# A change to a kernel

A Trainium2 kernel in raw Bass. Each change is traced through the code before it is run; then its result is given, and at the end why.

## The inputs

From the reference program:

~~~python
kernel_name = 'mk_seq_preln_d1_jaxref_r4_a8d051'
~~~

The reference program's inputs, by name, type and shape:

~~~text
L0_attn_x: float32 [4, 2048, 256]
L0_attn_ln_g: float32 [256]
L0_attn_ln_b: float32 [256]
L0_attn_h1_w1: float32 [256, 1024]
L0_attn_h1_b1: float32 [1024]
L0_attn_h1_w2: float32 [1024, 256]
L0_attn_h1_b2: float32 [256]
L0_attn_h2_w1: float32 [256, 1024]
L0_attn_h2_b1: float32 [1024]
L0_attn_h2_w2: float32 [1024, 256]
L0_attn_h2_b2: float32 [256]
L0_attn_fm_w1: float32 [256, 1024]
L0_attn_fm_b1: float32 [1024]
L0_attn_fm_w2: float32 [1024, 256]
L0_attn_fm_b2: float32 [256]
L0_ffn_routing_W: float32 [8, 256]
L0_ffn_expert_bias: float32 [8]
L0_ffn_sW1: float32 [256, 128]
L0_ffn_sb1: float32 [128]
L0_ffn_sW2: float32 [128, 256]
L0_ffn_sb2: float32 [256]
L0_ffn_rW1: float32 [8, 256, 128]
L0_ffn_rb1: float32 [8, 128]
L0_ffn_rW2: float32 [8, 128, 256]
L0_ffn_rb2: float32 [8, 256]
~~~

## The kernel

This version passes the check below. Parts that the changes do not touch are left out, as marked.

~~~python
from contextlib import ExitStack
import concourse.bass as bass
from concourse import mybir
F32 = mybir.dt.float32
F32R = mybir.dt.float32r
U32 = mybir.dt.uint32
ALU = mybir.AluOpType
ACT = mybir.ActivationFunctionType
P = 128
TOKENS_PER_BLOCK = 512
TILES = TOKENS_PER_BLOCK // P
CHUNK_TILES = 2
CHUNKS = TILES // CHUNK_TILES
EPS = 1e-5
def bass_preln_layer(nc, x, ln_g, ln_b, h1_w1, h1_b1, h1_w2, h1_b2, h2_w1, h2_b1, h2_w2, h2_b2,
                     fm_w1, fm_b1, fm_w2, fm_b2, routing_W, expert_bias, sW1, sb1, sW2, sb2,
                     rW1, rb1, rW2, rb2, out):
    batches, seq, D = x.shape
    DI = h1_w1.shape[1]
    NBLK = batches * seq // TOKENS_PER_BLOCK
    BLOCKS_PER_BATCH = seq // TOKENS_PER_BLOCK
    KD = D // P
    NH = DI // P
    EXPERTS = routing_W.shape[0]
    UNITS = EXPERTS + 1
# ... lines 26 to 29 left out
    x2_dram = nc.dram_tensor("x2_between_phases", (P, NBLK * TILES, D), F32, kind="Internal").ap()
    KB = 1024
    base = ((nc.sbuf_base + 31) // 32) * 32
    class Region:
        def __init__(self, at):
            self.at = at
        def put(self, name, shape, dt=F32):
            t = nc.alloc_sbuf_tensor_at(name, shape, dt, offset=self.at)
            n = 4
            for s in shape[1:]:
                n *= s
            self.at += (n + 31) // 32 * 32
            assert self.at <= nc.sbuf_usable_end, (name, self.at)
            return t
    with ExitStack() as ctx:
        def sem(name):
            return ctx.enter_context(nc.semaphore(name))
# ... lines 47 to 49 left out
        C_HALF, C_QUARTER, C_INVN, C_EPS, C_NEGHALF = (consts[:, j, :] for j in range(5))
# ... lines 51 to 53 left out
        ROW = dict(h2_b1=0, h1_b1=NH, fm_b1=2 * NH, h2_b2=3 * NH, h1_b2=3 * NH + KD, rb1=3 * NH + 2 * KD)
        ROW["sb1"] = ROW["rb1"] + EXPERTS
        ROW["routing"] = ROW["sb1"] + 1
        NROWS = ROW["routing"] + KD * EXPERTS
        cols = common.put("cols", [P, NROWS])
        def col(name, k=0):
            return cols[:, ROW[name] + k:ROW[name] + k + 1]
        phase_base = common.at
        r1 = Region(phase_base)
        W = {}
# ... lines 64 to 71 left out
        QT = [qreg.put(f"QT_{p_}", [P, KD, T4], F32R) for p_ in ("hi", "lo")]
        ntok = [r1.put(f"ntok_{p_}", [P, TILES, D], F32R) for p_ in ("hi", "lo")]
        KT = [r1.put(f"KT_{p_}", [P, KD, T4], F32R) for p_ in ("hi", "lo")]
# ... lines 75 to 86 left out
        G = [r1.put(f"G_{p_}", [P, 3, T4], F32R) for p_ in ("hi", "lo")]
# ... lines 88 to 90 left out
        SP_ = [r1.put(f"S_{p_}", [P, CHUNKS, 384], F32R) for p_ in ("hi", "lo")]
# ... lines 92 to 125 left out
        H = [r3.put(f"H_{p_}", [P, 3, T4], F32R) for p_ in ("hi", "lo")]
# ... lines 127 to 150 left out
        XT = [XT0, XT1]
        cfT = [cfT0, cfT1]
        bank = [ctx.enter_context(nc.psum_tensor(f"bank{j}", [P, 512], F32)) for j in range(8)]
        upB, A, B, M = bank[0:2], bank[2:4], bank[4:6], bank[6:8]
        up3, CB, Y, M1 = bank[0:3], bank[3:5], bank[5:7], bank[7]
        def tok2(b):
            return b[:, :].rearrange("p (t d) -> p t d", t=2)
# ... lines 158 to 169 left out
        def mm(o, lhsT, rhs, start=False, stop=False):
            return nc.tensor.matmul(o, lhsT, rhs, start=start, stop=stop, skip_group_check=True)
        def mm3(o, w, v, ws, vs, start=False, stop=False):
            mm(o, w[1][ws], v[0][vs], start=start)
            mm(o, w[0][ws], v[1][vs])
            return mm(o, w[0][ws], v[0][vs], stop=stop)
        HU = 2 * NH
        FU = 3 * NH
        def unit_base(i):
            return 0 if isinstance(i, int) and i == 0 else i * FU - NH
        def off(i):
            return 0 if isinstance(i, int) and i == 0 else 1
        MLP = ("h2", "h1", "fm")
        B1 = ("h2_b1", "h1_b1", "fm_b1")
        LAG = 3
        routing_cols = cols[:, ROW["routing"]:NROWS].rearrange("p (k e) -> p k e", k=KD)
        W2 = {(mlp, w): (W[mlp, w, "hi"], W[mlp, w, "lo"]) for mlp in MLP for w in (1, 2)}
        def zero_or_state(i):
            if isinstance(i, int):
                return 0 if i % BLOCKS_PER_BATCH == 0 else 1
            return (((i % BLOCKS_PER_BATCH) + 3) >> 2).with_bounds(min_val=0, max_val=1)
        def one(i):
            return bass.ds(i, 1) if not isinstance(i, int) else slice(i, i + 1)
        def par(i):
            return one(i % 2)
        BIAS_LO = 32
        ROUTE = 18
        LAST = UNITS - LAG
        def at_parity(q, even, odd):
            return m[odd] if q else m[even]
        def routing_bank(b, j):
            return A[j] if is_first(b) else M1
        def x2_of(b):
            slot = b % 4
            return x2[:, one(slot if isinstance(b, int) else slot.with_bounds(min_val=0, max_val=3)), :, :]\
                .rearrange("p o t d -> p (o t) d")
        def pairs(eng, body):
            body(0, 0, 2)
            with eng.Fori(0, NBLK // 2 - 2) as j:
                body(2 * j + 1, 1, 2)
                body(2 * j + 2, 0, 2)
            for b in range(NBLK - 3, NBLK):
                body(b, b % 2, min(2, NBLK - 1 - b))
        def is_first(b):
            return isinstance(b, int) and b == 0
        def half_count(b, q):
            return (b - q) // 2 + 1 if isinstance(b, int) else ((b - q) >> 1) + 1
        with nc.Block() as block:
            @block.sync
            def _(sp):
                def load(b, q):
                    sp.dma_start(x2_of(b), x2_dram[:, bass.ds(b * TILES, TILES), :])\
                      .then_inc(at_parity(q, "m_ldx_even", "m_ldx_odd"), 16)
                def store(b, q):
                    sp.wait_ge(m["m_yout"], 2 * (b + 1))
                    sp.wait_ge(m["m_whi"], 1)
                    sp.dma_start(out_tok[:, bass.ds(b * TILES, TILES), :], y[q][:, :, :])\
                      .then_inc(at_parity(q, "m_out_even", "m_out_odd"), 16)
                def store_then_load(b, q):
                    store(b, q)
                    load(b + 3, 1 - q)
# ... lines 231 to 245 left out
                def load_x(i):
                    sp.wait_ge(s["x_used"], i)
                    sp.wait_ge(s["x_used"], 1)
                    sp.dma_start(xin[:, :, :], x_tok[:, bass.ds(i * TILES, TILES), :]).then_inc(s["ld_x"], 16)
                def store_x2(i):
                    sp.wait_ge(s["x2_ready"], 2 * (i + 1) + 2)
                    sp.wait_ge(s["x2_ready"], 1)
                    sp.dma_start(x2_dram[:, bass.ds(i * TILES, TILES), :],
                                 resid[:, par(i), :, :].rearrange("p o t d -> p (o t) d")).then_inc(s["fb2_st_x2"], 16)
                load_x(1)
                with sp.Fori(1, NBLK - 1) as i:
                    load_x(i + 1)
                    store_x2(i - 1)
                sp.wait_ge(s["down_done"], unit_base(NBLK - 1) + HU)
                for k in range(KD):
                    sp.dma_start(e1_32[:, k, 0:EXPERTS, :], rW1[:, k * P:(k + 1) * P, :].rearrange("e p h -> p e h"))\
# ... lines 262 to 290 left out
            def _(pool):
# ... lines 292 to 304 left out
                def rstd(st, w, stat_sem, stat_count, done, done_before):
# ... lines 306 to 312 left out
                    for o, a, b, op in ((w[0], w[2], C_HALF, ALU.mult), (w[5], w[3], w[3], ALU.mult),
# ... lines 314 to 318 left out
                        k += 1
                def x2_rstd(b):
                    rstd(stats2, lnw2, m["m_stats"], TILES * (b + 1), m["m_rstd"], 10 * b)
                def act_pow(b):
                    pool.wait_ge(m["m_r"], ROUTE * b + 13)
                    g.tensor_tensor(rt[:, 8, :, :], rt[:, 6, :, :], half8[:, :, :], ALU.pow).then_inc(m["m_act"], 1)
                gB3 = gB[:, :].unsqueeze(1).to_broadcast([P, TILES, D])
                bB3 = bB[:, :].unsqueeze(1).to_broadcast([P, TILES, D])
                def norm_n(i):
                    rstd(stats, lnw, s["a_stats"], 8 * i + 4, s["a_rstd"], 20 * i)
                    rstd(stats, lnw, s["a_stats"], 8 * i + 8, s["a_rstd"], 20 * i + 10)
                    if isinstance(i, int) and i == 0:
                        return
                    pool.wait_ge(s["a_norm"], 2 * TILES * (i + 1))
                    g.tensor_tensor(n32[:, :, :], n32[:, :, :], gB3, ALU.mult).then_inc(s["a_out"], 1)
                    pool.wait_ge(s["a_out"], 2 * i + 1)
                    g.tensor_tensor(n32[:, :, :], n32[:, :, :], bB3, ALU.add).then_inc(s["a_out"], 1)
                def norm_t(i):
                    rstd(stats, lnw, s["e_stats"], 8 * i + 4, s["e_rstd"], 20 * i)
                    rstd(stats, lnw, s["e_stats"], 8 * i + 8, s["e_rstd"], 20 * i + 10)
                    if isinstance(i, int) and i == NBLK - 1:
                        return
                    pool.wait_ge(s["e_norm"], 2 * TILES * (i + 1))
                    g.tensor_tensor(work[:, :, :], work[:, :, :], gB3, ALU.mult).then_inc(s["e_out"], 1)
                    pool.wait_ge(s["e_out"], 2 * i + 1)
                    g.tensor_tensor(work[:, :, :], work[:, :, :], bB3, ALU.add).then_inc(s["e_out"], 1)
# ... lines 345 to 348 left out
                with pool.Fori(1, NBLK - 1) as i:
                    norm_n(i + 1)
                    norm_t(i)
                pool.wait_ge(s["down_done"], unit_base(NBLK - 1) + HU)
                g.memset(bias32[:, :], 0.0).then_inc(m["m_pool"], 1)
                g.memset(sel[:, :, :].bitcast(F32), 0.0).then_inc(m["m_pool"], 1)
# ... lines 355 to 357 left out
                for half in range(2):
                    pool.wait_ge(m["m_pool"], 3 + EXPERTS + half)
                    g.affine_select(out=sel[:, :, :], in_=sel[:, :, :].bitcast(F32), compare_op=ALU.not_equal,
                                    fill=1.0, base=-EXPERTS * half, pattern=[[-1, EXPERTS], [0, P]],
                                    channel_multiplier=1).then_inc(m["m_pool"], 1)
                pool.wait_ge(s["delta_ready"], 2 * NBLK)
                g.memset(cfx[:, :, :], 0.0).then_inc(m["m_pool"], 1)
                pool.wait_ge(m["m_pool"], 14)
                for r in (0, BIAS_LO):
                    g.memset(cfx[:, :, r + 2 * EXPERTS:r + 2 * EXPERTS + 1], 1.0).then_inc(m["m_pool"], 1)
                norm_t(NBLK - 1)
                x2_rstd(0)
                act_pow(0)
                x2_rstd(1)
                def turn(b, q, ahead):
                    if ahead >= 1:
                        act_pow(b + 1)
                    if ahead >= 2:
                        x2_rstd(b + 2)
                pairs(pool, turn)
            @block.scalar
            def _(act):
                a = nc.scalar
                def hi_weights(key):
                    act.wait_ge(s[f"ld_{key[0]}w{key[1]}"], 16)
                    if key == ("fm", 1):
                        act.wait_ge(s["w_lo"], 4)
                    a.copy(W[key[0], key[1], "hi"][:, :, :], stage[key][:, :, :]).then_inc(s["w_hi"], 1)
                def unit(i, u, j, ht, slot_off, between=None):
                    U = unit_base(i) + u
                    slot = (slot_off + u) % 3
                    known_first = isinstance(i, int) and i == 0
                    act.wait_ge(s["up_ready"], U + 1)
                    if not (known_first and u < 3):
# ... lines 392 to 400 left out
                def hi_T(dst, banks, ps, hi, before):
                    for k in range(KD):
                        act.wait_ge(s[ps], before + k + 1)
                        a.copy(dst[0][:, k, :], banks[k][:, :]).then_inc(s[hi], 1)
                def nT_hi(i):
                    hi_T(nT, A, "nT_ps", "nT_hi", 2 * i)
                    a.copy(ntok[0][:, :, :], n32[:, :, :]).then_inc(s["ntok_hi"], 1)
                def state_hi(c, i):
                    if c == 0:
                        if not (isinstance(i, int) and i == 0):
                            act.wait_ge(s["state_add"], 2 * i)
                            act.wait_ge(s["qs_done"], 2 * i - 1)
                        src = state[:, one(zero_or_state(i)), :]
                    else:
                        act.wait_ge(s["state_add"], 2 * i + 1)
                        if not (isinstance(i, int) and i == 0):
                            act.wait_ge(s["qs_done"], 2 * i)
                        src = state[:, 1:2, :]
                    a.copy(St[c][0][:, :], src.rearrange("p o n -> p (o n)")).then_inc(s["state_hi"], 1)
                def next_units(i):
                    for u in range(LAG):
                        unit(i, u, 0, u, off(i))
                def h_part(i):
                    first = isinstance(i, int) and i == 0
                    for u in range(LAG, HU):
                        unit(i, u, u // NH, u % NH, off(i))
                        if u == 9 and not first:
                            hi_T(n2T, M, "n2T_ps", "n2T_hi", 2 * (i - 1))
                        if first and u in (8, 9):
                            hi_weights(("fm", u - 7))
                        if u == 10:
                            for f in range(KD):
                                if f == 0:
                                    act.wait_ge(s["k_ready"], i + 1)
                                else:
                                    act.wait_ge(s["down_done"], unit_base(i) + NH)
                                a.activation(KT32[:, f, :], A[f][:, :], ACT.Identity,
                                             bias=col("h2_b2", f)).then_inc(s["k_f32"], 1)
                                a.activation(KT[0][:, f, :], A[f][:, :], ACT.Identity,
                                             bias=col("h2_b2", f)).then_inc(s["k_hi"], 1)
                        if u == 13:
                            if first:
                                act.wait_ge(s["w_lo"], 6)
                            for h in range(2):
                                act.wait_ge(s["ktok_ps"], 2 * i + h + 1)
                                a.copy(Ktok[0][:, 2 * h:2 * h + 2, :], tok2(M[h])).then_inc(s["ktok_hi"], 1)
                def fm_units(i, lo_, hi_, base):
                    for v_ in range(lo_, hi_):
                        q_first = (lambda: QT_hi(i, 0)) if base == HU and v_ == LAG - 1 else None
                        unit(i, base + v_, 2, v_, 1, q_first)
                def QT_hi(i, f):
                    if f == 0:
                        act.wait_ge(s["q_ready"], i + 1)
                    else:
                        act.wait_ge(s["down_done"], unit_base(i) + HU)
                    a.activation(QT[0][:, f, :], B[f][:, :], ACT.Identity,
                                 bias=col("h1_b2", f)).then_inc(s["q_hi"], 1)
                def attention(i, last):
                    if isinstance(i, int) and i == 0:
                        QT_hi(i, 0)
                    QT_hi(i, 1)
# ... lines 462 to 470 left out
                    if not last:
                        nT_hi(i + 1)
                def XT_hi(b, q, k):
                    act.wait_ge(m["m_T_ps"], 2 * b + k + 1)
                    a.copy(XT[q][0][:, k, :], routing_bank(b, k)[:, :]).then_inc(m["m_T_hi"], 1)
                def softplus_tables(b):
                    a.preload_act_table_set("natural_log_exp_and_others")
                    act.wait_ge(m["m_r"], ROUTE * b + 4)
                    a.activation(rt[:, 3, :, :], rt[:, 2, :, :], ACT.Exp, scale=-1.0).then_inc(m["m_exp"], 1)
                    act.wait_ge(m["m_r"], ROUTE * b + 5)
                    a.activation(rt[:, 5, :, :], rt[:, 4, :, :], ACT.Ln).then_inc(m["m_ln"], 1)
                def cfT_out(b, q):
                    act.wait_ge(m["m_cfT_ps"], b + 1)
                    a.copy(cfT[q][:, :], routing_bank(b, 1)[:, :]).then_inc(m["m_cfT"], 1)
# ... lines 485 to 512 left out
                act.wait_ge(m["m_out_odd"], 16)
                act.wait_ge(m["m_out_even"], 16)
                a.copy(eW1[0][:, :, :, :], e1_32[:, :, :, :]).then_inc(m["m_whi"], 1)
                a.copy(eW2[0][:, :, :], e2_32[:, :, :]).then_inc(m["m_whi"], 1)
                a.copy(biasR[:, :], bias32[:, :]).then_inc(m["m_whi"], 1)
                hi_T(n2T, M, "n2T_ps", "n2T_hi", 2 * last)
                fm_units(NBLK, 0, 2, 0)
                for k in range(KD):
                    XT_hi(0, 0, k)
                fm_units(NBLK, 2, 4, 0)
                softplus_tables(0)
                fm_units(NBLK, 4, NH, 0)
                def turn(b, q, ahead):
                    first = is_first(b)
                    late = 2 * int(first)
                    cfT_out(b, q)
                    for u in range(UNITS):
                        U = UNITS * b + u
                        slot, two = u % 3, (q + u) % 2
                        bias = col("rb1", u) if u < EXPERTS else col("sb1")
                        act.wait_ge(m["m_up"], U + 1)
                        if not (first and u < 2):
                            act.wait_ge(m["m_split"], U - 1)
                        a.activation(s32[:, two, :], up3[slot][:, :], ACT.Silu, bias=bias).then_inc(m["m_silu"], 1)
                        if not (first and u < 3):
                            act.wait_ge(m["m_down"], U - 2)
                        if u < EXPERTS:
                            act.wait_ge(m["m_mult"], EXPERTS * b + u + 1)
                            a.copy(H[0][:, slot, :], h32[:, two, :]).then_inc(m["m_hhi"], 1)
                        else:
                            a.activation(H[0][:, slot, :], up3[slot][:, :], ACT.Silu, bias=bias)\
                             .then_inc(m["m_hhi"], 1)
                        if ahead >= 1:
                            if u - late in (0, 1):
                                XT_hi(b + 1, 1 - q, u - late)
                            if u - late == 2:
                                softplus_tables(b + 1)
                pairs(act, turn)
            @block.vector
            def _(dve):
                v = nc.vector
                def lo(dst, src, hi):
                    return v.tensor_tensor(dst, src, hi.bitcast(F32), ALU.subtract)
                def lo_weights(key, before):
                    dve.wait_ge(s["w_hi"], before + 1)
                    lo(W[key[0], key[1], "lo"][:, :, :], stage[key][:, :, :],
                       W[key[0], key[1], "hi"][:, :, :]).then_inc(s["w_lo"], 1)
                def lo_T(dst, banks, hi, lo_, before):
                    for k in range(KD):
                        dve.wait_ge(s[hi], before + k + 1)
                        lo(dst[1][:, k, :], banks[k][:, :], dst[0][:, k, :]).then_inc(s[lo_], 1)
                def nT_lo(i):
                    lo_T(nT, A, "nT_hi", "nT_lo", 2 * i)
                    dve.wait_ge(s["ntok_hi"], i + 1)
                    lo(ntok[1][:, :, :], n32[:, :, :], ntok[0][:, :, :]).then_inc(s["ntok_lo"], 1)
                def row_stats(buf, done):
                    for t in range(TILES):
                        v.bn_stats(stats[:, t, :], buf[:, t, :]).then_inc(done, 1)
                def normalise(dst, src, done):
                    for t in range(TILES):
                        v.tensor_scalar(dst[:, t, :], src[:, t, :], lnw[:, 0, t:t + 1], lnw[:, 1, t:t + 1],
                                        ALU.subtract, ALU.mult).then_inc(done, 1)
                def scale_shift(buf, at_sem, at_count, norm_sem, norm_count, done, done_before):
                    dve.wait_ge(at_sem, at_count)
                    dve.wait_ge(norm_sem, norm_count)
                    v.tensor_tensor(buf[:, :, :], buf[:, :, :], gB[:, :].unsqueeze(1).to_broadcast([P, TILES, D]),
                                    ALU.mult).then_inc(done, 1)
                    dve.wait_ge(done, done_before + 1)
                    v.tensor_tensor(buf[:, :, :], buf[:, :, :], bB[:, :].unsqueeze(1).to_broadcast([P, TILES, D]),
                                    ALU.add).then_inc(done, 1)
                def xa_of(i):
                    return xa[:, par(i), :, :].rearrange("p o t d -> p (o t) d")
                def resid_of(i):
                    return resid[:, par(i), :, :].rearrange("p o t d -> p (o t) d")
                def a_step(i, step):
                    if step == 0:
                        dve.wait_ge(s["ld_x"], 16 * (i + 1))
                        row_stats(xin, s["a_stats"])
                    elif step == 1:
                        dve.wait_ge(s["a_rstd"], 20 * i + 10)
                        normalise(xa_of(i), xin, s["a_norm"])
                    elif step == 2:
                        dve.wait_ge(s["a_norm"], 2 * TILES * i + TILES)
                        v.tensor_copy(touch1[:, :], lnw[:, 0, :])
                        row_stats(xa_of(i), s["a_stats"])
                    else:
                        dve.wait_ge(s["a_rstd"], 20 * i + 20)
                        normalise(n32, xa_of(i), s["a_norm"])
                def residual(i):
                    dve.wait_ge(s["fb2_st_x2"], 16 if isinstance(i, int) and i == 0 else 16 * i)
                    v.tensor_tensor(resid_of(i), xin[:, :, :], xa_of(i), ALU.add).then_inc(s["x_used"], 1)
                    dve.wait_ge(s["x_used"], i + 1)
                    v.tensor_tensor(resid_of(i), resid_of(i), fb2B[:, :].unsqueeze(1).to_broadcast([P, TILES, D]),
                                    ALU.add).then_inc(s["resid_set"], 1)
                def unit(i, u, slot_off):
                    U = unit_base(i) + u
                    slot = (slot_off + u) % 3
                    dve.wait_ge(s["gelu_done"], U + 1)
                    lo(G[1][:, slot, :], G32[:, u % 2, :], G[0][:, slot, :]).then_inc(s["split_ready"], 1)
                def e_step(i, step):
                    w3 = work[:, :, :]
                    if step == 0:
                        dve.wait_ge(s["t_gelu"], 2 * i + 2)
                        row_stats(work, s["e_stats"])
                    elif step == 1:
                        dve.wait_ge(s["e_rstd"], 20 * i + 10)
                        normalise(work, work, s["e_norm"])
                    elif step == 2:
                        dve.wait_ge(s["e_norm"], 2 * TILES * i + TILES)
                        v.tensor_tensor(w3, w3, gB[:, :].unsqueeze(1).to_broadcast([P, TILES, D]),
# ... lines 623 to 635 left out
                def state_lo(c, i):
                    dve.wait_ge(s["state_hi"], 2 * i + c + 1)
                    src = state[:, one(zero_or_state(i)), :] if c == 0 else state[:, 1:2, :]
                    lo(St[c][1][:, :], src.rearrange("p o n -> p (o n)"), St[c][0][:, :]).then_inc(s["state_lo"], 1)
                def add_delta(c, i):
                    dve.wait_ge(s["delta_ready"], 2 * i + c + 1)
                    src = state[:, one(zero_or_state(i)), :] if c == 0 else state[:, 1:2, :]
                    dve.wait_ge(s["state_lo"], 2 * i + c + 1)
                    v.tensor_tensor(state[:, 1, :], M[c][:, :], src.rearrange("p o n -> p (o n)"),
                                    ALU.add).then_inc(s["state_add"], 1)
                def next_units(i):
                    for u in range(LAG):
                        unit(i, u, off(i))
# ... lines 649 to 671 left out
                def QT_lo(i, f):
                    dve.wait_ge(s["q_hi"], 2 * i + f + 1)
                    v.scalar_tensor_tensor(out=QT[1][:, f, :], in0=B[f][:, :], scalar=col("h1_b2", f),
                                           in1=QT[0][:, f, :].bitcast(F32), op0=ALU.add,
                                           op1=ALU.subtract).then_inc(s["q_lo"], 1)
                def attention(i, last):
# ... lines 678 to 694 left out
                    if not last:
                        state_lo(0, i + 1)
                        nT_lo(i + 1)
                def x2_out(i, units):
                    r = resid_of(i)
                    dve.wait_ge(s["resid_set"], i + 1)
                    for h in range(2):
                        if h == 0:
                            dve.wait_ge(s["f_ready"], i + 1)
                        else:
                            dve.wait_ge(s["down_done"], units)
                        v.tensor_tensor(r[:, 2 * h:2 * h + 2, :], tok2(B[h]), r[:, 2 * h:2 * h + 2, :],
                                        ALU.add).then_inc(s["x2_ready"], 1)
                def fm_units(i, lo_, hi_, base, e_block=None):
                    for v_ in range(lo_, hi_):
                        if base == HU and v_ == LAG - 1:
                            QT_lo(i, 0)
                        unit(i, base + v_, 1)
                        if e_block is not None and v_ > LAG:
                            e_step(e_block, v_ - LAG - 1)
                def x2_stats(b, q):
                    dve.wait_ge(at_parity(q, "m_ldx_even", "m_ldx_odd"), 16 * half_count(b, q))
                    v.tensor_copy(touch[:, 0:4], ident[:, 0:4])
                    for t in range(TILES):
                        v.bn_stats(stats2[:, t, :], x2_of(b)[:, t, :]).then_inc(m["m_stats"], 1)
                def x2_normalise(b):
                    dve.wait_ge(m["m_rstd"], 10 * (b + 1))
                    if not is_first(b):
                        dve.wait_ge(m["m_T_ps"], 2 * b)
                    for t in range(TILES):
                        v.tensor_scalar(xn[:, t, :], x2_of(b)[:, t, :], lnw2[:, 0, t:t + 1], lnw2[:, 1, t:t + 1],
                                        ALU.subtract, ALU.mult).then_inc(m["m_norm"], 1)
                def XT_lo(b, q, k):
                    dve.wait_ge(m["m_T_hi"], 2 * b + k + 1)
                    lo(XT[q][1][:, k, :], routing_bank(b, k)[:, :], XT[q][0][:, k, :]).then_inc(m["m_T_lo"], 1)
                def r_step(b, k):
                    dve.wait_ge(m["m_r"], ROUTE * b + k)
                R = [rt[:, j, :, :] for j in range(11)]
                def softplus_start(b):
                    lg = routing_bank(b, 0)[:, 0:TILES * 2 * EXPERTS].rearrange("p (t e) -> p t e", t=TILES)
                    r = m["m_r"]
                    dve.wait_ge(m["m_lg_ps"], b + 1)
                    v.tensor_tensor(R[0], lg[:, :, EXPERTS:2 * EXPERTS],
                                    ebB[:, :].unsqueeze(1).to_broadcast([P, TILES, EXPERTS]), ALU.add).then_inc(r, 1)
                    r_step(b, 1)
                    v.tensor_tensor(R[1], lg[:, :, 0:EXPERTS], R[0], ALU.add).then_inc(r, 1)
                    r_step(b, 2)
                    v.tensor_scalar(R[0], R[1], -1.0, None, ALU.mult).then_inc(r, 1)
                    r_step(b, 3)
                    v.tensor_tensor(R[2], R[1], R[0], ALU.max).then_inc(r, 1)
                    dve.wait_ge(m["m_exp"], b + 1)
                    v.tensor_scalar(R[4], R[3], 1.0, None, ALU.add).then_inc(r, 1)
                def softplus_end(b):
                    r = m["m_r"]
                    r_step(b, 5)
                    v.tensor_scalar(R[0], R[4], -1.0, None, ALU.add).then_inc(r, 1)
                    r_step(b, 6)
                    v.tensor_scalar(R[7], R[0], 1e-30, None, ALU.max).then_inc(r, 1)
                    r_step(b, 7)
                    v.reciprocal(R[9], R[7]).then_inc(r, 1)
                    v.scalar_tensor_tensor(out=R[0], in0=R[0], scalar=0.0, in1=R[3], op0=ALU.is_equal,
                                           op1=ALU.mult).then_inc(r, 1)
                    r_step(b, 9)
                    v.tensor_tensor(R[9], R[9], R[3], ALU.mult).then_inc(r, 1)
                    v.scalar_tensor_tensor(out=R[0], in0=R[1], scalar=0.0, in1=R[0], op0=ALU.max,
                                           op1=ALU.add).then_inc(r, 1)
                    r_step(b, 11)
                    dve.wait_ge(m["m_ln"], b + 1)
                    v.tensor_tensor(R[6], R[5], R[9], ALU.mult).then_inc(r, 1)
                    r_step(b, 12)
                    v.tensor_tensor(R[6], R[6], R[0], ALU.add).then_inc(r, 1)
                def select(b):
                    r = m["m_r"]
                    v.tensor_copy(touch[:, 0:4], R[1][:, :, 0])
                    for t in range(TILES):
                        mx = v.max(top8[:, t, :], R[1][:, t, :])
                    mx.then_inc(r, 1)
                    r_step(b, 14)
                    v.tensor_copy(touch[:, 4:8], top8[:, :, 0])
                    for t in range(TILES):
                        mx = v.max_index(topi[:, t, :], top8[:, t, :], R[1][:, t, :])
                    mx.then_inc(r, 1)
                    r_step(b, 15)
                    v.tensor_copy(topf[:, :, 0:2], topi[:, :, 0:2]).then_inc(r, 1)
                    r_step(b, 16)
                    io = iota[:, :].unsqueeze(1).to_broadcast([P, TILES, EXPERTS])
                    v.tensor_tensor(R[10], io, topf[:, :, 0:1].to_broadcast([P, TILES, EXPERTS]), ALU.is_equal)
                    v.tensor_tensor(R[2], io, topf[:, :, 1:2].to_broadcast([P, TILES, EXPERTS]),
                                    ALU.is_equal).then_inc(r, 1)
                    r_step(b, 17)
                    v.tensor_tensor(R[10], R[10], R[2], ALU.add).then_inc(r, 1)
                def combine(b):
                    dve.wait_ge(m["m_act"], b + 1)
                    r_step(b, ROUTE)
                    v.tensor_tensor(R[7], R[10], R[8], ALU.mult).then_inc(m["m_cf"], 1)
                    dve.wait_ge(m["m_cf"], 2 * b + 1)
                    if not is_first(b):
                        dve.wait_ge(m["m_cfT_ps"], b)
                    v.tensor_copy(cfh[:, :, :], R[7]).then_inc(m["m_cf"], 1)
                    dve.wait_ge(m["m_cf"], 2 * b + 2)
                    for r in (0, BIAS_LO):
                        v.tensor_copy(cfx[:, :, r:r + EXPERTS], cfh[:, :, :].bitcast(F32))
                        last = lo(cfx[:, :, r + EXPERTS:r + 2 * EXPERTS], R[7], cfh[:, :, :])
                    last.then_inc(m["m_cfx"], 1)
                def output(b, q):
                    if not is_first(b):
                        dve.wait_ge(at_parity(q, "m_out_even", "m_out_odd"), 16 * half_count(b, q))
                    for h in range(2):
                        dve.wait_ge(m["m_y"], 2 * b + h + 1)
                        v.tensor_tensor(y[q][:, 2 * h:2 * h + 2, :], tok2(Y[h]), x2_of(b)[:, 2 * h:2 * h + 2, :],
                                        ALU.add).then_inc(m["m_yout"], 1)
# ... lines 806 to 826 left out
                with dve.Fori(1, NBLK - 1) as i:
# ... lines 828 to 831 left out
                    next_units(i + 1)
                    x2_out(i - 1, unit_base(i + 1))
                last = NBLK - 1
                h_part(last, True)
                fm_units(last, 0, LAG, HU)
                attention(last, True)
                for v_ in range(LAG, NH):
                    unit(last, HU + v_, 1)
                    for step in ((0,), (1,), (2, 3), (4,), (5,))[v_ - LAG]:
                        e_step(last, step)
                    if v_ == LAG + 3:
                        x2_stats(0, 0)
                scale_shift(work, s["ld_const"], 16 * 2, s["e_norm"], 2 * TILES * NBLK, s["e_out"], 2 * last)
                lo_T(n2T, M, "n2T_hi", "n2T_lo", 2 * last)
                x2_out(last - 1, unit_base(NBLK))
                x2_normalise(0)
                dve.wait_ge(m["m_whi"], 1)
                lo(rw[:, :, EXPERTS:2 * EXPERTS], routing_cols, rw[:, :, 0:EXPERTS]).then_inc(m["m_wlo"], 1)
                fm_units(NBLK, 0, 2, 0)
                for k in range(KD):
                    XT_lo(0, 0, k)
                fm_units(NBLK, 2, 3, 0)
                softplus_start(0)
                dve.wait_ge(m["m_whi"], 4)
                lo(eW1[1][:, :, :, :].rearrange("p k e h -> p (k e h)"), e1_32[:, :, :, :].rearrange("p k e h -> p (k e h)"),
                   eW1[0][:, :, :, :].rearrange("p k e h -> p (k e h)")).then_inc(m["m_wlo"], 1)
                fm_units(NBLK, 3, 4, 0)
                softplus_end(0)
                select(0)
                fm_units(NBLK, 4, 5, 0)
                lo(eW2[1][:, :, :], e2_32[:, :, :], eW2[0][:, :, :]).then_inc(m["m_wlo"], 1)
                low = slice(BIAS_LO, 2 * BIAS_LO)
                lo(biasR[low, :], bias32[low, :], biasR[low, :]).then_inc(m["m_wlo"], 1)
                fm_units(NBLK, 5, 6, 0)
                x2_stats(1, 1)
                fm_units(NBLK, 6, 7, 0)
                dve.wait_ge(m["m_pool"], 16)
                combine(0)
                fm_units(NBLK, 7, NH, 0)
                x2_normalise(1)
                def turn(b, q, ahead):
                    late = 2 * int(is_first(b))
                    if is_first(b):
                        x2_out(NBLK - 1, unit_base(NBLK) + NH)
                    for u in range(UNITS):
                        U = UNITS * b + u
                        slot, two = u % 3, (q + u) % 2
                        if u < EXPERTS:
                            dve.wait_ge(m["m_silu"], U + 1)
                            dve.wait_ge(m["m_cfb"], EXPERTS * b + u + 1)
                            v.tensor_tensor(h32[:, two, :], CB[u % 2][:, :], s32[:, two, :],
                                            ALU.mult).then_inc(m["m_mult"], 1)
                        if not is_first(b) and u == LAG - 1:
                            output(b - 1, 1 - q)
                        if ahead >= 1 and u == 6 + late // 2:
                            combine(b + 1)
                        dve.wait_ge(m["m_hhi"], U + 1)
                        lo(H[1][:, slot, :], (h32 if u < EXPERTS else s32)[:, two, :],
                           H[0][:, slot, :]).then_inc(m["m_split"], 1)
                        if ahead >= 1:
                            if u - late in (0, 1):
                                XT_lo(b + 1, 1 - q, u - late)
                            if u - late == 2:
                                softplus_start(b + 1)
                            if u - late == 3:
                                softplus_end(b + 1)
                            if u - late == 4:
                                select(b + 1)
                        if ahead >= 2:
                            if u == 5:
                                x2_stats(b + 2, q)
                            if u == 7:
                                x2_normalise(b + 2)
                pairs(dve, turn)
                output(NBLK - 1, 1)
            @block.tensor
            def _(pe):
                t_ = nc.tensor
                def up(i, u, j, ht, src):
                    U = unit_base(i) + u
                    first = isinstance(i, int) and i == 0
                    if not (first and u < 2):
                        pe.wait_ge(s["gelu_done"], U - 1)
                    b = upB[u % 2]
                    w = W2[MLP[j], 1]
                    for k in range(KD):
                        last = mm3(b[:, :], w, src, (slice(None), k, slice(ht * P, ht * P + P)),
                                   (slice(None), k, slice(None)), start=(k == 0), stop=(k == KD - 1))
                    last.then_inc(s["up_ready"], 1)
                def down_rows(i, u, ht, slot_off):
                    pe.wait_ge(s["split_ready"], unit_base(i) + u + 1)
                    slot = (slot_off + u) % 3
                    for t in range(TILES):
                        last = mm3(tok2(B[t // 2])[:, t % 2, :], G, W2["fm", 2],
                                   (slice(None), slot, slice(t * P, t * P + P)), (slice(None), ht, slice(None)),
                                   start=(ht == 0 and t % 2 == 0), stop=(ht == NH - 1))
                        if ht == NH - 1 and t % 2 == 1 and t < TILES - 1:
                            last.then_inc(s["f_ready"], 1)
                    return last
                def transposes(src_tile, banks, ps):
                    for k in range(KD):
                        for t in range(TILES):
                            last = t_.transpose(banks[k][:, t * P:(t + 1) * P], src_tile[:, t, k * P:(k + 1) * P],
                                                ident[:, :])
                        last.then_inc(s[ps], 1)
                def T_nT(i):
                    pe.wait_ge(s["a_out"], 2 * i + 2)
                    if not (isinstance(i, int) and i == 0):
                        pe.wait_ge(s["s_masked"], 4 * i)
                    transposes(n32, A, "nT_ps")
                def T_n2T(i):
                    pe.wait_ge(s["e_out"], 2 * i + 2)
                    transposes(work, M, "n2T_ps")
                def down_h(i, u, o):
                    j = u // NH
                    ht = u % NH
                    acc, ready = ((A, "k_ready"), (B, "q_ready"))[j]
                    if ht == 0 and not (isinstance(i, int) and i == 0):
                        if j == 0:
                            pe.wait_ge(s["t_gelu"], 2 * i)
                        else:
                            pe.wait_ge(s["x2_ready"], 2 * i)
                    pe.wait_ge(s["split_ready"], unit_base(i) + u + 1)
                    slot = (o + u) % 3
                    w = W2[MLP[j], 2]
# ... lines 957 to 963 left out
                def down(i, u):
                    if u < HU:
                        down_h(i, u, off(i))
                        return
                    if u == HU:
                        pe.wait_ge(s["q_lo"], 2 * i + 2)
                    down_rows(i, u, u - HU, 1).then_inc(s["down_done"], 1)
                def next_units(i, has_fm):
                    pe.wait_ge(s["nT_lo"], 2 * (i + 1))
                    for u in range(LAG):
                        up(i, u, 0, u, nT)
                        if has_fm:
                            down(i - 1, FU - LAG + u)
                def h_part(i):
                    first = isinstance(i, int) and i == 0
                    for u in range(LAG, HU):
                        if first and u in (3, 8, 11):
                            pe.wait_ge(s["w_lo"], {3: 2, 8: 3, 11: 4}[u])
                        up(i, u, u // NH, u % NH, nT)
                        down(i, u - LAG)
                        if u == 9 and not first:
                            T_n2T(i - 1)
                        if u == 13:
                            pe.wait_ge(s["k_f32"], 2 * i + 2)
                            if not first:
                                pe.wait_ge(s["n2T_lo"], 2 * i)
                            for h in range(2):
# ... lines 991 to 1032 left out
                        T_nT(i + 1)
                def fm_units(i, lo_, hi_):
                    if lo_ == 0:
                        pe.wait_ge(s["n2T_lo"], 2 * i)
                    for v_ in range(lo_, hi_):
                        up(i, HU + v_, 2, v_, n2T)
                        down(i, HU + v_ - LAG)
                def T_X(b, k):
                    if k == 0:
                        pe.wait_ge(m["m_norm"], TILES * (b + 1))
                        if is_first(b):
                            pe.wait_ge(s["s_masked"], 4 * NBLK)
                        else:
                            pe.wait_ge(m["m_cfT"], b)
                    elif not is_first(b):
                        pe.wait_ge(m["m_T_lo"], 2 * b + 1)
                    for t in range(TILES):
                        last = nc.tensor.transpose(routing_bank(b, k)[:, t * P:(t + 1) * P], xn[:, t, k * P:(k + 1) * P],
                                                   ident[:, :])
                    last.then_inc(m["m_T_ps"], 1)
                def logits(b, q):
                    pe.wait_ge(m["m_T_lo"], 2 * (b + 1))
                    E2 = 2 * EXPERTS
                    for t in range(TILES):
                        for k in range(KD):
                            for part in (1, 0):
                                last = mm(routing_bank(b, 0)[:, t * E2:(t + 1) * E2], XT[q][part][:, k, t * P:(t + 1) * P],
                                          rw[:, k, :], start=(t == 0 and k == 0 and part == 1),
                                          stop=(k == KD - 1 and part == 0))
                    last.then_inc(m["m_lg_ps"], 1)
                def T_cf(b):
                    pe.wait_ge(m["m_cfx"], b + 1)
                    for t in range(TILES):
                        last = nc.tensor.transpose(routing_bank(b, 1)[:, t * P:(t + 1) * P], cfx[:, t, :], ident[:, :])
                    last.then_inc(m["m_cfT_ps"], 1)
                def expert_up(b, q, u):
                    U = UNITS * b + u
                    if not (is_first(b) and u < 3):
                        pe.wait_ge(m["m_hhi"], U - 2)
                    elif u < 2:
                        pe.wait_ge(s["gelu_done"], unit_base(NBLK) + NH - 1 + u)
                    for k in range(KD):
                        last = mm3(up3[u % 3][:, :], eW1, XT[q], (slice(None), k, u, slice(None)),
                                   (slice(None), k, slice(None)), start=(k == 0), stop=(k == KD - 1))
                    last.then_inc(m["m_up"], 1)
                def spread(b, q, u):
                    if u == 0:
                        pe.wait_ge(m["m_cfT"], b + 1)
                    if not (is_first(b) and u < 2):
                        pe.wait_ge(m["m_mult"], EXPERTS * b + u - 1)
                    elif u == 1:
                        pe.wait_ge(s["x2_ready"], 2 * NBLK + 1)
                    mm(CB[u % 2][:, :], sel[:, u, :], cfT[q][:, :], start=True, stop=True).then_inc(m["m_cfb"], 1)
                def expert_down(b, u):
                    pe.wait_ge(m["m_split"], UNITS * b + u + 1)
                    for t in range(TILES):
                        if u == 0 and t % 2 == 0 and not is_first(b):
                            pe.wait_ge(m["m_yout"], 2 * b - 1 + t // 2)
                        elif u == 0 and t == 0:
                            pe.wait_ge(m["m_wlo"], 4)
                            pe.wait_ge(s["x2_ready"], 2 * NBLK + 2)
                        last = mm3(tok2(Y[t // 2])[:, t % 2, :], H, eW2, (slice(None), u % 3, slice(t * P, t * P + P)),
                                   (slice(None), u, slice(None)), start=(u == 0 and t % 2 == 0))
                    last.then_inc(m["m_down"], 1)
                def biases(b, q):
                    rows = slice(0, 2 * BIAS_LO)
                    for t in range(TILES):
                        last = mm(tok2(Y[t // 2])[:, t % 2, :], cfT[q][rows, t * P:(t + 1) * P], biasR[rows, :],
                                  stop=True)
                        if t % 2 == 1:
                            last.then_inc(m["m_y"], 1)
# ... lines 1104 to 1130 left out
                for v_ in range(NH + LAG):
                    if v_ < NH:
                        up(NBLK, v_, 2, v_, n2T)
                    else:
                        if v_ == NH:
                            pe.wait_ge(m["m_wlo"], 2)
                        expert_up(0, 0, v_ - NH)
                    if v_ >= LAG:
                        if v_ == LAG:
                            pe.wait_ge(s["x2_ready"], 2 * NBLK)
                        down_rows(NBLK, v_ - LAG, v_ - LAG, 1).then_inc(s["down_done"], 1)
                    if v_ == 1:
                        T_X(0, 0)
                        T_X(0, 1)
                    if v_ == 2:
                        pe.wait_ge(m["m_wlo"], 1)
                        logits(0, 0)
                    if v_ == NH + 1:
                        T_cf(0)
                spread(0, 0, 0)
                def turn(b, q, ahead):
                    first = is_first(b)
                    late = 2 * int(first)
                    for u in range(UNITS):
                        lead_in = first and u < LAG
                        if not lead_in:
                            expert_up(b, q, u)
                        if u == 0 and not first:
                            expert_down(b - 1, LAST)
                            spread(b, q, 0)
                        elif u > 0:
                            if u < EXPERTS:
                                spread(b, q, u)
                            if u >= LAG:
                                expert_down(b, u - LAG)
                            elif not first:
                                expert_down(b - 1, LAST + u)
                                if u == LAG - 1:
                                    biases(b - 1, 1 - q)
                        if ahead >= 1:
                            if u - late in (0, 1):
                                T_X(b + 1, u - late)
                            if u - late == 2:
                                logits(b + 1, 1 - q)
                            if u == UNITS - 1:
                                T_cf(b + 1)
                pairs(pe, turn)
                for u in range(LAST, UNITS):
                    expert_down(NBLK - 1, u)
                biases(NBLK - 1, 1)
_INS = ["L0_attn_x", "L0_attn_ln_g", "L0_attn_ln_b", "L0_attn_h1_w1", "L0_attn_h1_b1", "L0_attn_h1_w2",
        "L0_attn_h1_b2", "L0_attn_h2_w1", "L0_attn_h2_b1", "L0_attn_h2_w2", "L0_attn_h2_b2", "L0_attn_fm_w1",
        "L0_attn_fm_b1", "L0_attn_fm_w2", "L0_attn_fm_b2", "L0_ffn_routing_W", "L0_ffn_expert_bias",
        "L0_ffn_sW1", "L0_ffn_sb1", "L0_ffn_sW2", "L0_ffn_sb2", "L0_ffn_rW1", "L0_ffn_rb1", "L0_ffn_rW2",
        "L0_ffn_rb2"]
_OUTS = [((4, 2048, 256), "float32")]
def kernel(**inputs):
# ... lines 1188 to 1193 left out
    for name in _INS:
        a = _np.ascontiguousarray(inputs[name])
        arrays[f"in_{name}_dram"] = a
        args.append(nc.dram_tensor(f"in_{name}_dram", a.shape, _mybir.dt.from_np(a.dtype), kind="ExternalInput").ap())
    for i, (shape, dtype) in enumerate(_OUTS):
        dt = _mybir.dt.from_np(_np.dtype(dtype))
        args.append(nc.dram_tensor(f"out_{i}_dram", shape, dt, kind="ExternalOutput").ap())
# ... lines 1201 to 1204 left out
~~~

## The check

Each version is built for the chip and then run in the instruction-level simulator with its race detector on. The run must end, and the outputs must be finite and agree with the reference within bounds. A version can fail by a data race, a semaphore race, a deadlock, NaN or inf, wrong values, a read of memory that it has not written, or a refusal by the build. The simulator fills memory that was never written with NaN and refuses most reads of bytes that still belong to an earlier tile. The race detector takes semaphore waits and drains, with what follows from them, as order. Queue order serves between TensorE's matmuls and transposes, except in the row-tile case below; on another engine it does not order a compute instruction's write after an earlier compute instruction's read, whatever the distance. It also counts as data races, when nothing orders them, two engines on one PSUM bank and 32-partition quadrant, reads included; two matmuls from different row tiles of one tiling mode into one bank and quadrant; and two Pool instructions in which different Q7 cores both read or both write the same 16 partitions, the cores being counted from each operand's start partition. A wait on an engine's compute instruction covers its earlier compute instructions. Most reads of SBUF or PSUM bytes last written under another tensor's name are refused, padding included.

## Change 1, to the kernel above

~~~diff
--- before.py
+++ after.py
@@ -367,8 +367,8 @@
                     g.memset(cfx[:, :, r + 2 * EXPERTS:r + 2 * EXPERTS + 1], 1.0).then_inc(m["m_pool"], 1)
                 norm_t(NBLK - 1)
                 x2_rstd(0)
+                x2_rstd(1)
                 act_pow(0)
-                x2_rstd(1)
                 def turn(b, q, ahead):
                     if ahead >= 1:
                         act_pow(b + 1)
@@ -522,9 +522,10 @@
                 fm_units(NBLK, 2, 4, 0)
                 softplus_tables(0)
                 fm_units(NBLK, 4, NH, 0)
+                XT_hi(1, 1, 0)
                 def turn(b, q, ahead):
                     first = is_first(b)
-                    late = 2 * int(first)
+                    late = int(first)
                     cfT_out(b, q)
                     for u in range(UNITS):
                         U = UNITS * b + u
@@ -543,8 +544,8 @@
                             a.activation(H[0][:, slot, :], up3[slot][:, :], ACT.Silu, bias=bias)\
                              .then_inc(m["m_hhi"], 1)
                         if ahead >= 1:
-                            if u - late in (0, 1):
-                                XT_hi(b + 1, 1 - q, u - late)
+                            if u in (0, 1) and not (first and u == 1):
+                                XT_hi(b + 1, 1 - q, u + late)
                             if u - late == 2:
                                 softplus_tables(b + 1)
                 pairs(act, turn)
@@ -843,15 +844,16 @@
                         x2_stats(0, 0)
                 scale_shift(work, s["ld_const"], 16 * 2, s["e_norm"], 2 * TILES * NBLK, s["e_out"], 2 * last)
                 lo_T(n2T, M, "n2T_hi", "n2T_lo", 2 * last)
-                x2_out(last - 1, unit_base(NBLK))
-                x2_normalise(0)
                 dve.wait_ge(m["m_whi"], 1)
                 lo(rw[:, :, EXPERTS:2 * EXPERTS], routing_cols, rw[:, :, 0:EXPERTS]).then_inc(m["m_wlo"], 1)
+                x2_normalise(0)
+                x2_out(last - 1, unit_base(NBLK))
                 fm_units(NBLK, 0, 2, 0)
                 for k in range(KD):
                     XT_lo(0, 0, k)
                 fm_units(NBLK, 2, 3, 0)
                 softplus_start(0)
+                x2_stats(1, 1)
                 dve.wait_ge(m["m_whi"], 4)
                 lo(eW1[1][:, :, :, :].rearrange("p k e h -> p (k e h)"), e1_32[:, :, :, :].rearrange("p k e h -> p (k e h)"),
                    eW1[0][:, :, :, :].rearrange("p k e h -> p (k e h)")).then_inc(m["m_wlo"], 1)
@@ -863,14 +865,14 @@
                 low = slice(BIAS_LO, 2 * BIAS_LO)
                 lo(biasR[low, :], bias32[low, :], biasR[low, :]).then_inc(m["m_wlo"], 1)
                 fm_units(NBLK, 5, 6, 0)
-                x2_stats(1, 1)
+                x2_normalise(1)
                 fm_units(NBLK, 6, 7, 0)
                 dve.wait_ge(m["m_pool"], 16)
                 combine(0)
                 fm_units(NBLK, 7, NH, 0)
-                x2_normalise(1)
+                XT_lo(1, 1, 0)
                 def turn(b, q, ahead):
-                    late = 2 * int(is_first(b))
+                    late = int(is_first(b))
                     if is_first(b):
                         x2_out(NBLK - 1, unit_base(NBLK) + NH)
                     for u in range(UNITS):
@@ -883,14 +885,14 @@
                                             ALU.mult).then_inc(m["m_mult"], 1)
                         if not is_first(b) and u == LAG - 1:
                             output(b - 1, 1 - q)
-                        if ahead >= 1 and u == 6 + late // 2:
+                        if ahead >= 1 and u == 6 + late:
                             combine(b + 1)
                         dve.wait_ge(m["m_hhi"], U + 1)
                         lo(H[1][:, slot, :], (h32 if u < EXPERTS else s32)[:, two, :],
                            H[0][:, slot, :]).then_inc(m["m_split"], 1)
                         if ahead >= 1:
-                            if u - late in (0, 1):
-                                XT_lo(b + 1, 1 - q, u - late)
+                            if u in (0, 1) and not (is_first(b) and u == 1):
+                                XT_lo(b + 1, 1 - q, u + late)
                             if u - late == 2:
                                 softplus_start(b + 1)
                             if u - late == 3:
@@ -1042,7 +1044,7 @@
                         pe.wait_ge(m["m_norm"], TILES * (b + 1))
                         if is_first(b):
                             pe.wait_ge(s["s_masked"], 4 * NBLK)
-                        else:
+                        elif not (isinstance(b, int) and b == 1):
                             pe.wait_ge(m["m_cfT"], b)
                     elif not is_first(b):
                         pe.wait_ge(m["m_T_lo"], 2 * b + 1)
@@ -1147,10 +1149,11 @@
                         logits(0, 0)
                     if v_ == NH + 1:
                         T_cf(0)
+                        T_X(1, 0)
                 spread(0, 0, 0)
                 def turn(b, q, ahead):
                     first = is_first(b)
-                    late = 2 * int(first)
+                    late = int(first)
                     for u in range(UNITS):
                         lead_in = first and u < LAG
                         if not lead_in:
@@ -1168,8 +1171,8 @@
                                 if u == LAG - 1:
                                     biases(b - 1, 1 - q)
                         if ahead >= 1:
-                            if u - late in (0, 1):
-                                T_X(b + 1, u - late)
+                            if u in ((1,) if first else (0, 1)):
+                                T_X(b + 1, u)
                             if u - late == 2:
                                 logits(b + 1, 1 - q)
                             if u == UNITS - 1:
~~~

### Trace

1. The hunks, in order.
- Pool: `x2_rstd(1)` moves ahead of `act_pow(0)` (`stats2`, `lnw2`, `rt`; `m_stats`, `m_rstd`, `m_act`).
- ACT: `XT_hi(1, 1, 0)` added before the turns; `late` for block 0 falls from 2 to 1; the in-turn `XT_hi` index becomes `u + late` (`XT[1]`, bank 7, `m_T_ps`, `m_T_hi`).
- DVE lead-in: the `rw` low part goes before `x2_normalise(0)`, which goes before `x2_out(last - 1, ...)`; `x2_stats(1, 1)` goes after `softplus_start(0)`; `x2_normalise(1)` goes before unit 6; `XT_lo(1, 1, 0)` is added.
- DVE turn: `late` becomes 1, `combine` sits at `6 + late`, and `XT_lo` is re-indexed.
- PE: `T_X` drops the `m_cfT` wait for integer b = 1; `T_X(1, 0)` is added at `v_ == NH + 1`; turn 0 keeps only `T_X(1, 1)`, at u = 1; `logits(1)` moves to u = 3.

2. Constants. The five-entry step tuple indexed by `v_ - LAG` over `range(LAG, NH)` gives NH = 8. Shape (4, 2048, 256) gives NBLK = 16 and KD = 2. The `m_pool` counts fit EXPERTS = 8, so UNITS = 9.

3. Pool order. Can `x2_rstd(1)` ahead of `act_pow(0)` block the chain? It waits for `m_stats` 8, from `x2_stats(1, 1)`. DVE now issues that after `softplus_start(0)`, which needs `m_exp` but not `m_act`. `act_pow(0)` then waits for `m_r` 13 from `softplus_end(0)`, which follows on DVE without needing Pool. `combine(0)` is the first to need `m_act` 1, and it is later. No cycle appears among the printed waits.

4. `lnw2` and `stats2`. Does Pool overwrite `lnw2` while `x2_normalise(0)` reads it? `m_stats` 8 is raised by DVE after that normalise, and a wait covers earlier instructions of the engine. Does `x2_stats(1, 1)` overwrite `stats2` under Pool? DVE has already passed `m_rstd` 10 in `x2_normalise(0)`. Both accesses are ordered.

5. The load feeding the moved statistics. `x2_stats(1, 1)` waits for `m_ldx_odd` 16. The issue of `load(1)` is in left-out SP lines, so whether it depends on DVE units 3 to 5 cannot be read. Block 1 itself was stored long before, and `x2_out(last - 1)` still precedes these statistics.

6. The lead-in swap. `rw` needs `m_whi` 1. ACT issues the visible `m_whi` copies before `hi_T(n2T, ...)`, whose `n2T_hi` DVE has already awaited, so this does not stall in a cycle. `x2_normalise(0)` needs `m_rstd` 10 from Pool, after `norm_t(NBLK - 1)`, and no printed line there waits for `x2_ready` of block 14. PE takes `m_norm` at `v_ == 1` and `x2_ready` 2·NBLK only at `v_ == LAG`, so the new order agrees with PE's order.

7. `xn`. `x2_normalise(1)` overwrites `xn` after `m_rstd` 20 and `m_T_ps` 2. The latter is raised by `T_X(0, 1)` at `v_ == 1`, so block 0's reads are over. `T_X(1, 0)` waits for `m_norm` 8. Later, `x2_normalise(2)` waits for `m_T_ps` 4, which is `T_X(1, 1)`. The single buffer remains protected.

8. The dropped wait. `m_cfT` guards the coefficient transpose of the previous block in the routing bank. `routing_bank(0, 1)` is `A[1]`, bank 3, whereas `routing_bank(1, 0)` is `M1`, bank 7. So block 0's `cfT_out` reads a different bank. In the Fori bodies `b + 1` is symbolic and at least 2, so they keep the wait; the tail bodies carry integers near NBLK and keep it too.

9. Who else has bank 7 when `T_X(1, 0)` writes? `M = bank[6:8]` held n2T. DVE's `lo_T(n2T, M, ...)` precedes `x2_normalise(1)` on DVE, and it waited for ACT's `n2T_hi`. Hence `m_norm` 8 covers both readers. Earlier `add_delta` reads are covered likewise. `B` is banks 4 and 5, `up3` banks 0 to 2, `CB` banks 3 and 4, `Y` banks 5 and 6. The Trainium skill on PSUM says engines must be kept apart by bank and quadrant, and that holds here.

10. Lead-in cycle test at `v_ = 9`. `expert_up(0, 0, 1)` needs `gelu_done` through unit 7, which ACT completes before `XT_hi(1, 1, 0)`. `down_rows` of unit 6 needs DVE unit 6. `T_cf(0)` needs `combine(0)`, which follows that unit. `T_X(1, 0)` needs `x2_normalise(1)`, before that unit. It raises `m_T_ps` to 3. ACT then raises `m_T_hi` to 3, and DVE, after unit 7, raises `m_T_lo` to 3. PE at `v_ = 10` needs only unit 7's split. All move.

11. Turn 0. ACT goes from `XT_hi(1, 1, 0)` to `cfT_out(0)`, whose `m_cfT_ps` 1 is already issued. At u = 0 ACT finishes `H` with `m_mult` 1, then `XT_hi(1, 1, 1)` waits for `m_T_ps` 4. PE at u = 1 runs `spread(0, 0, 1)`, needing `x2_ready` 2·NBLK + 1 from DVE's `x2_out` at the turn's start, then `T_X(1, 1)`, needing `m_T_lo` 3. Neither depends on ACT's blocked instruction. DVE's u = 0 does its multiply and split before waiting for `m_T_hi` 4. The bank is rewritten only after both of its readers have finished.

12. u = 3. PE runs `expert_up` (`m_hhi` 1), `spread` (`m_mult` 2), `expert_down(0, 0)`, then `logits(1)` at `m_T_lo` 4. ACT's u = 3 needs `m_up` 4, `m_split` 2 and `m_down` 1, all reachable. DVE's `softplus_start(1)` gets `m_lg_ps` 2, and ACT's tables get `m_r` 22. DVE then takes `softplus_end` at u = 4, `select` at 5 and `combine` at 7, unchanged from `6 + 2 // 2`. Pool's `act_pow(1)` gets `m_r` 31 well before `combine(1)`.

13. Middle and last trips. With `late = 0`, ACT and DVE run k = 0, 1 at u = 0, 1 and PE runs `T_X(b + 1, u)`, with the original counts. For b = 15 `ahead` is 0 and nothing is prefetched. Exactly two increments per block remain on `m_T_ps`, `m_T_hi` and `m_T_lo`.

14. `XT[1]` is written earlier, after `m_T_ps` 3 rather than after turn 0 began. Could its bytes still serve phase one? PE's down unit 7, DVE's split of unit 7 and the last `x2_out` may still run. The definition of `XT1` is left out, so an overlap with `G`, `G32`, `stage` or `resid` can be neither shown nor excluded. `n2T` would be safe, as its last `up` precedes `T_X(1, 0)` on PE.

15. Weighing. No printed line gives a race, a wrong count or a cycle. The riskiest new access is PE's early write of bank 7, closed by `pe.wait_ge(m["m_norm"], TILES * (b + 1))`. The residual risk is the unseen placement of `XT1`, and less so the issue of `load(1)`. The forecast is a pass.

Verdict before the run: it passes the check (chance of passing: 76 in 100).

### Result

The version passed the check.

## Why change 1 passed

A near version deadlocked:

~~~text
DeadlockException: Deadlock detected!
simulate(): machine quiescent with 60 timeline(s) still parked — deadlock:
  core 0 I-1482: parked on SemWait { wait: SyncWait { sync_type: semaphore, id: 176, ant_name: Some("m_T_ps"), wait_mode: sem_ge_imm, wait_value: Some(3), wait_reg: None }, receive_overhead_ns: 8 }
  core 0 I-232: parked on SemWait { wait: SyncWait { sync_type: semaphore, id: 161, ant_name: Some("x2_ready"), wait_mode: sem_ge_imm, wait_value: Some(34), wait_reg: None }, receive_overhead_ns: 0 }
[cut]
~~~

From that version to this one:

~~~diff
--- before.py
+++ after.py
@@ -368,6 +368,6 @@
                 norm_t(NBLK - 1)
                 x2_rstd(0)
+                x2_rstd(1)
                 act_pow(0)
-                x2_rstd(1)
                 def turn(b, q, ahead):
                     if ahead >= 1:
@@ -854,4 +854,5 @@
                 fm_units(NBLK, 2, 3, 0)
                 softplus_start(0)
+                x2_stats(1, 1)
                 dve.wait_ge(m["m_whi"], 4)
                 lo(eW1[1][:, :, :, :].rearrange("p k e h -> p (k e h)"), e1_32[:, :, :, :].rearrange("p k e h -> p (k e h)"),
@@ -860,5 +861,4 @@
                 softplus_end(0)
                 select(0)
-                x2_stats(1, 1)
                 fm_units(NBLK, 4, 5, 0)
                 lo(eW2[1][:, :, :], e2_32[:, :, :], eW2[0][:, :, :]).then_inc(m["m_wlo"], 1)
@@ -1045,5 +1045,5 @@
                         if is_first(b):
                             pe.wait_ge(s["s_masked"], 4 * NBLK)
-                        else:
+                        elif not (isinstance(b, int) and b == 1):
                             pe.wait_ge(m["m_cfT"], b)
                     elif not is_first(b):
~~~

The tightest place is `T_X(1, 0)`, now issued in the PE lead-in. ACT runs `XT_hi(1, 1, 0)`, which waits for `m_T_ps` 3, before `cfT_out(0)`, which raises `m_cfT` to 1. `T_X(1, 0)` is what raises `m_T_ps` to 3. Had it kept `pe.wait_ge(m["m_cfT"], b)` with b = 1, PE and ACT would wait on each other. The new `elif not (isinstance(b, int) and b == 1):` breaks that cycle.

The near version kept the `else:`. Its message parks a wait on `m_T_ps` 3, and of the printed waits only ACT's `XT_hi(1, 1, 0)` has that count; PE's `m_cfT` wait is not in the printed part. The parked `x2_ready` 34 is likely a consequence: block 15's `x2_out` stands on DVE after `XT_lo(1, 1, 0)`, which needs `m_T_hi` 3.

Dropping the wait is safe by the code. `routing_bank(0, 1)` is bank 3 and `routing_bank(1, 0)` is bank 7, and bank 7's last n2T readers are covered by `m_norm` 8, raised after `lo_T(n2T, M, ...)`. In the unchanged kernel the wait was harmless because `cfT_out(0)` came before `XT_hi(1, 1, 0)`. The deciding rule is in-order waiting on each queue, from the code and the message.

The trace in hindsight. The forecast was right. Steps 8 to 11 decided it: bank 3 against bank 7, `m_norm` 8 over bank 7's readers, and the `m_T_ps` 3, `m_T_hi` 3, `m_T_lo` 3 chain. Step 8 weighed the dropped `m_cfT` wait only as a guard for the bank; it did not say that keeping it would close a cycle through `XT_hi(1, 1, 0)` and `cfT_out(0)`, although step 11 gives that ACT order. Steps 5 and 14 rested on left-out lines, the issue of `load(1)` and the place of `XT1`; the pass settles both for the simulator, not for the chip.

To carry over. When a producer is hoisted ahead of another engine's step, check every wait it carries: one whose increment now stands behind its own consumer closes a cycle, and dropping it is sound only if the bank's remaining readers are ordered another way.
